# Ternary weight quantisation on VectorE during setup: fused threshold-and-scale per group, buffer aliases, and the order of setup work

A Trainium2 kernel in raw Bass, reviewed for correctness before it was run.

## The reference

~~~python
import numpy as np
import jax
import jax.numpy as jnp
def _softmax(x, axis=-1):
    return jax.nn.softmax(x, axis=axis)
def _gelu(x):
    return jax.nn.gelu(x, approximate=True)
def _silu(x):
    return jax.nn.silu(x)
def _sigmoid(x):
    return jax.nn.sigmoid(x)
def _layernorm(x, axis=-1, eps=1e-05):
    m = jnp.mean(x, axis=axis, keepdims=True)
    v = jnp.var(x, axis=axis, keepdims=True)
    return (x - m) / jnp.sqrt(v + eps)
def _scatter_add(tgt, idx, src, axis=0):
    return tgt.at[idx].add(src)
def _segment_sum(src, seg, n):
    return jax.ops.segment_sum(src, seg, n)
kernel_name = 'mk_macaron_d2_jaxref_r8_c91a48'
def setup_inputs(seed: int=0):
    np.random.seed(seed)
    _w = jnp.asarray
    def _L0_attn_setup():
        import math
        import jax, jax.numpy as jnp
        import numpy as np
        HEAD_DIM = 128
        NUM_HEADS = 16
        ROPE_BASE = 10000.0
        def _rope_tables(seq_len, dim, dtype):
            inv_freq = 1.0 / ROPE_BASE ** (jnp.arange(0, dim, 2, dtype=jnp.float32) / dim)
            t = jnp.arange(seq_len, dtype=jnp.float32)
            freqs = jnp.einsum('i,j->ij', t, inv_freq)
            emb = jnp.concatenate([freqs, freqs], axis=-1)
            return (jnp.cos(emb).astype(dtype), jnp.sin(emb).astype(dtype))
        def _rotate_half(x):
            x1, x2 = jnp.split(x, 2, axis=-1)
            return jnp.concatenate([-x2, x1], axis=-1)
        def _apply_rope(x, cos, sin):
            return x * cos[None, :, None, :] + _rotate_half(x) * sin[None, :, None, :]
        key = jax.random.key(seed)
        k1, k2, k3 = jax.random.split(key, 3)
        B, S, dim = (2, 256, 256)
        out_dim = (NUM_HEADS + 2 * NUM_HEADS) * HEAD_DIM
        x = jax.random.normal(k1, (B, S, dim), dtype=jnp.float32)
        w_qkv = jax.random.normal(k2, (out_dim, dim), dtype=jnp.float32) * 0.02
        w_out = jax.random.normal(k3, (dim, NUM_HEADS * HEAD_DIM), dtype=jnp.float32) * 0.02
        return {'x': x, 'w_qkv': w_qkv, 'w_out': w_out}
    _L0_attn_in = _L0_attn_setup()
    def _L0_ffn_setup():
        import jax, jax.numpy as jnp
        import numpy as np
        GROUP_SIZE = 64
        def ternary_quant(w_fp32, g=GROUP_SIZE):
            w = w_fp32.astype(jnp.bfloat16)
            w_g = w.reshape(-1, g)
            scale = jnp.clip(jnp.mean(jnp.abs(w_g), axis=-1, keepdims=True), 1e-08, None)
            q = jnp.clip(jnp.round(w_g / scale), -1, 1)
            w_hat = (q * scale).reshape(w.shape)
            return w + jax.lax.stop_gradient(w_hat - w)
        def rms_norm(x):
            eps = jnp.finfo(x.dtype).eps.astype(jnp.float32)
            xf = x.astype(jnp.float32)
            inv = jax.lax.rsqrt(jnp.mean(xf * xf, axis=-1, keepdims=True) + eps)
            return (xf * inv).astype(x.dtype)
        key = jax.random.key(seed)
        k1, k2, k3 = jax.random.split(key, 3)
        B, S, D = (2, 256, 256)
        H = 4 * D
        x = jax.random.normal(k1, (B, S, D), dtype=jnp.float32).astype(jnp.bfloat16)
        w_gate_up = jax.random.normal(k2, (2 * H, D), dtype=jnp.float32) * 0.02
        w_proj = jax.random.normal(k3, (D, H), dtype=jnp.float32) * 0.02
        return {'x': x, 'w_gate_up': w_gate_up, 'w_proj': w_proj}
    _L0_ffn_in = _L0_ffn_setup()
    def _L1_attn_setup():
        import jax, jax.numpy as jnp
        import numpy as np
        HIDDEN = 256
        GAMMA = 0.96875
        SCALE_BASE = 64
        def _xpos(x, downscale=False):
            B, L, d = x.shape
            half = d // 2
            scale_vec = (jnp.arange(0, d, 2, dtype=jnp.float32) + 0.4 * d) / (1.4 * d)
            power = jnp.arange(L, dtype=jnp.float32) / SCALE_BASE
            scale = scale_vec[None, :] ** power[:, None]
            inv_freq = 1.0 / 10000.0 ** (jnp.arange(half, dtype=jnp.float32) / half)
            sinusoid = jnp.arange(L, dtype=jnp.float32)[:, None] * inv_freq[None, :]
            sin, cos = (jnp.sin(sinusoid), jnp.cos(sinusoid))
            if downscale:
                scale = 1.0 / scale
            sin_s = jnp.repeat(sin * scale, 2, axis=-1)
            cos_s = jnp.repeat(cos * scale, 2, axis=-1)
            x1 = x[..., 0::2]
            x2 = x[..., 1::2]
            rot = jnp.stack((-x2, x1), axis=-1).reshape(x.shape)
            return x * cos_s[None] + rot * sin_s[None]
        def _decay_matrix(L):
            n = jnp.arange(L)[:, None]
            m = jnp.arange(L)[None, :]
            mask = n >= m
            D = jnp.where(mask, GAMMA ** jnp.maximum(n - m, 0).astype(jnp.float32), 0.0)
            return D
        key = jax.random.key(seed)
        kx, kq, kk, kv = jax.random.split(key, 4)
        B, S, H = (4, 256, HIDDEN)
        X = jax.random.normal(kx, (B, S, H), dtype=jnp.float32)
        W_Q = jax.random.normal(kq, (H, H), dtype=jnp.float32) / H
        W_K = jax.random.normal(kk, (H, H), dtype=jnp.float32) / H
        W_V = jax.random.normal(kv, (H, H), dtype=jnp.float32) / H
        return {'X': X, 'W_Q': W_Q, 'W_K': W_K, 'W_V': W_V}
    _L1_attn_in = _L1_attn_setup()
    def _L1_ffn_setup():
        import jax, jax.numpy as jnp
        import numpy as np
        TOPK = 2
        key = jax.random.key(seed)
        ks = jax.random.split(key, 10)
        B, S, D = (2, 256, 256)
        E, I = (8, 128)
        ISH = 1 * I
        std = 0.02
        x = jax.random.normal(ks[0], (B, S, D), jnp.float32)
        gate_w = jax.random.normal(ks[1], (E, D), jnp.float32) * std
        gate_b = jnp.zeros((E,), jnp.float32)
        W1 = jax.random.normal(ks[2], (E, I, D), jnp.float32) * std
        W2 = jax.random.normal(ks[3], (E, D, I), jnp.float32) * std
        W3 = jax.random.normal(ks[4], (E, I, D), jnp.float32) * std
        Ws1 = jax.random.normal(ks[5], (ISH, D), jnp.float32) * std
        Ws2 = jax.random.normal(ks[6], (D, ISH), jnp.float32) * std
        Ws3 = jax.random.normal(ks[7], (ISH, D), jnp.float32) * std
        return {'x': x, 'gate_w': gate_w, 'gate_b': gate_b, 'W1': W1, 'W2': W2, 'W3': W3, 'Ws1': Ws1, 'Ws2': Ws2, 'Ws3': Ws3}
    _L1_ffn_in = _L1_ffn_setup()
    _d = {'L0_attn_x': _L0_attn_in['x'], 'L0_attn_w_qkv': _L0_attn_in['w_qkv'], 'L0_attn_w_out': _L0_attn_in['w_out'], 'L0_ffn_w_gate_up': _L0_ffn_in['w_gate_up'], 'L0_ffn_w_proj': _L0_ffn_in['w_proj'], 'L1_attn_W_Q': _L1_attn_in['W_Q'], 'L1_attn_W_K': _L1_attn_in['W_K'], 'L1_attn_W_V': _L1_attn_in['W_V'], 'L1_ffn_gate_w': _L1_ffn_in['gate_w'], 'L1_ffn_gate_b': _L1_ffn_in['gate_b'], 'L1_ffn_W1': _L1_ffn_in['W1'], 'L1_ffn_W2': _L1_ffn_in['W2'], 'L1_ffn_W3': _L1_ffn_in['W3'], 'L1_ffn_Ws1': _L1_ffn_in['Ws1'], 'L1_ffn_Ws2': _L1_ffn_in['Ws2'], 'L1_ffn_Ws3': _L1_ffn_in['Ws3']}
    _x0 = _d['L0_attn_x']
    _d['L0_attn_x'] = jax.random.normal(jax.random.fold_in(jax.random.key(seed), 1), (2, 1024, 256), dtype=_x0.dtype)
    del _x0
    return _d
def reference(L0_attn_x, L0_attn_w_qkv, L0_attn_w_out, L0_ffn_w_gate_up, L0_ffn_w_proj, L1_attn_W_Q, L1_attn_W_K, L1_attn_W_V, L1_ffn_gate_w, L1_ffn_gate_b, L1_ffn_W1, L1_ffn_W2, L1_ffn_W3, L1_ffn_Ws1, L1_ffn_Ws2, L1_ffn_Ws3):
    def _L0_attn_ref(x, w_qkv, w_out):
        import math
        import jax, jax.numpy as jnp
        import numpy as np
        HEAD_DIM = 128
        NUM_HEADS = 16
        ROPE_BASE = 10000.0
        def _rope_tables(seq_len, dim, dtype):
            inv_freq = 1.0 / ROPE_BASE ** (jnp.arange(0, dim, 2, dtype=jnp.float32) / dim)
            t = jnp.arange(seq_len, dtype=jnp.float32)
            freqs = jnp.einsum('i,j->ij', t, inv_freq)
            emb = jnp.concatenate([freqs, freqs], axis=-1)
            return (jnp.cos(emb).astype(dtype), jnp.sin(emb).astype(dtype))
        def _rotate_half(x):
            x1, x2 = jnp.split(x, 2, axis=-1)
            return jnp.concatenate([-x2, x1], axis=-1)
        def _apply_rope(x, cos, sin):
            return x * cos[None, :, None, :] + _rotate_half(x) * sin[None, :, None, :]
        B, S, _ = x.shape
        H, D = (NUM_HEADS, HEAD_DIM)
        qkv = jnp.einsum('bsd,od->bso', x, w_qkv)
        qkv = qkv.reshape(B, S, 3 * H, D)
        q = qkv[:, :, :H, :]
        k = qkv[:, :, H:2 * H, :]
        v = qkv[:, :, 2 * H:, :]
        cos, sin = _rope_tables(S, D, x.dtype)
        q = _apply_rope(q, cos, sin)
        k = _apply_rope(k, cos, sin)
        scale = 1.0 / math.sqrt(D)
        logits = jnp.einsum('bqhd,bkhd->bhqk', q, k) * scale
        attn = jax.nn.softmax(logits.astype(jnp.float32), axis=-1).astype(logits.dtype)
        out = jnp.einsum('bhqk,bkhd->bqhd', attn, v)
        out = out.reshape(B, S, H * D)
        return jnp.einsum('bso,do->bsd', out, w_out)
    def _L0_ffn_ref(x, w_gate_up, w_proj):
        import jax, jax.numpy as jnp
        import numpy as np
        GROUP_SIZE = 64
        def ternary_quant(w_fp32, g=GROUP_SIZE):
            w = w_fp32.astype(jnp.bfloat16)
            w_g = w.reshape(-1, g)
            scale = jnp.clip(jnp.mean(jnp.abs(w_g), axis=-1, keepdims=True), 1e-08, None)
            q = jnp.clip(jnp.round(w_g / scale), -1, 1)
            w_hat = (q * scale).reshape(w.shape)
            return w + jax.lax.stop_gradient(w_hat - w)
        def rms_norm(x):
            eps = jnp.finfo(x.dtype).eps.astype(jnp.float32)
            xf = x.astype(jnp.float32)
            inv = jax.lax.rsqrt(jnp.mean(xf * xf, axis=-1, keepdims=True) + eps)
            return (xf * inv).astype(x.dtype)
        wq_gu = ternary_quant(w_gate_up)
        gu = jnp.einsum('bsd,hd->bsh', x, wq_gu)
        gate, up = jnp.split(gu, 2, axis=-1)
        h = jax.nn.silu(gate) * up
        hn = rms_norm(h)
        wq_p = ternary_quant(w_proj)
        return jnp.einsum('bsh,dh->bsd', hn, wq_p)
    def _L1_attn_ref(X, W_Q, W_K, W_V):
        import jax, jax.numpy as jnp
        import numpy as np
        HIDDEN = 256
        GAMMA = 0.96875
        SCALE_BASE = 64
        def _xpos(x, downscale=False):
            B, L, d = x.shape
            half = d // 2
            scale_vec = (jnp.arange(0, d, 2, dtype=jnp.float32) + 0.4 * d) / (1.4 * d)
            power = jnp.arange(L, dtype=jnp.float32) / SCALE_BASE
            scale = scale_vec[None, :] ** power[:, None]
            inv_freq = 1.0 / 10000.0 ** (jnp.arange(half, dtype=jnp.float32) / half)
            sinusoid = jnp.arange(L, dtype=jnp.float32)[:, None] * inv_freq[None, :]
            sin, cos = (jnp.sin(sinusoid), jnp.cos(sinusoid))
            if downscale:
                scale = 1.0 / scale
            sin_s = jnp.repeat(sin * scale, 2, axis=-1)
            cos_s = jnp.repeat(cos * scale, 2, axis=-1)
            x1 = x[..., 0::2]
            x2 = x[..., 1::2]
            rot = jnp.stack((-x2, x1), axis=-1).reshape(x.shape)
            return x * cos_s[None] + rot * sin_s[None]
        def _decay_matrix(L):
            n = jnp.arange(L)[:, None]
            m = jnp.arange(L)[None, :]
            mask = n >= m
            D = jnp.where(mask, GAMMA ** jnp.maximum(n - m, 0).astype(jnp.float32), 0.0)
            return D
        B, S, H = X.shape
        Q = _xpos(X @ W_Q)
        K = _xpos(X @ W_K, downscale=True)
        V = X @ W_V
        D = _decay_matrix(S)
        att = jnp.einsum('bnh,bmh->bnm', Q, K) * D[None]
        return att @ V
    def _L1_ffn_ref(x, gate_w, gate_b, W1, W2, W3, Ws1, Ws2, Ws3):
        import jax, jax.numpy as jnp
        import numpy as np
        TOPK = 2
        B, S, D = x.shape
        xt = x.reshape(-1, D)
        T = xt.shape[0]
        E = gate_w.shape[0]
        logits = xt @ gate_w.T
        scores = jax.nn.softmax(logits.astype(jnp.float32), axis=-1)
        biased = scores + gate_b
        _, idx = jax.lax.top_k(biased, TOPK)
        weights = jnp.take_along_axis(scores, idx, axis=1).astype(x.dtype)
        dw = jnp.zeros((T, E), x.dtype).at[jnp.arange(T)[:, None], idx].add(weights)
        h = jax.nn.silu(jnp.einsum('td,eid->tei', xt, W1)) * jnp.einsum('td,eid->tei', xt, W3)
        y = jnp.einsum('tei,edi,te->td', h, W2, dw)
        z = jax.nn.silu(xt @ Ws1.T) * (xt @ Ws3.T) @ Ws2.T
        return (y + z).reshape(B, S, D)
    x = L0_attn_x
    x = x + 0.5 * _L0_ffn_ref(_layernorm(x, axis=-1), L0_ffn_w_gate_up, L0_ffn_w_proj)
    x = x + _L0_attn_ref(_layernorm(x, axis=-1), L0_attn_w_qkv, L0_attn_w_out)
    x = x + 0.5 * _L0_ffn_ref(_layernorm(x, axis=-1), L0_ffn_w_gate_up, L0_ffn_w_proj)
    x = x + 0.5 * _L1_ffn_ref(_layernorm(x, axis=-1), L1_ffn_gate_w, L1_ffn_gate_b, L1_ffn_W1, L1_ffn_W2, L1_ffn_W3, L1_ffn_Ws1, L1_ffn_Ws2, L1_ffn_Ws3)
    x = x + _L1_attn_ref(_layernorm(x, axis=-1), L1_attn_W_Q, L1_attn_W_K, L1_attn_W_V)
    x = x + 0.5 * _L1_ffn_ref(_layernorm(x, axis=-1), L1_ffn_gate_w, L1_ffn_gate_b, L1_ffn_W1, L1_ffn_W2, L1_ffn_W3, L1_ffn_Ws1, L1_ffn_Ws2, L1_ffn_Ws3)
    return x
_drawn_inputs = setup_inputs
def setup_inputs(seed=0):
    import zlib
    import numpy as np
    out = dict(_drawn_inputs(seed))
    spreads = {'L1_ffn_gate_b': (0.0, 0.8)}
    factors = {'L0_attn_w_qkv': 6.049,
     'L0_attn_w_out': 6.131,
     'L1_attn_W_Q': 4.063,
     'L1_attn_W_K': 4.008,
     'L1_attn_W_V': 4.024,
     'L1_ffn_gate_w': 8.0,
     'L1_ffn_W1': 8.0,
     'L1_ffn_W2': 8.0,
     'L1_ffn_W3': 8.0,
     'L1_ffn_Ws1': 5.248,
     'L1_ffn_Ws2': 5.156,
     'L1_ffn_Ws3': 5.153}
    for name, (base, spread) in spreads.items():
        noise = np.random.default_rng([zlib.crc32(name.encode()), seed]).standard_normal(out[name].shape)
        drawn = base * np.exp(spread * noise) if base else spread * noise
        out[name] = jnp.asarray(drawn.astype(out[name].dtype))
    for name, factor in factors.items():
        out[name] = (out[name] * factor).astype(out[name].dtype)
    return out
~~~

## The kernel before

This version passed the check below.

Parts that the change does not touch are left out, as marked.

~~~python
import math
import numpy as np
import concourse.bass as bass
from concourse import mybir
from concourse.alu_op_type import AluOpType as ALU
B, S, D = 2, 1024, 256
P = 128
TT = S // P
DC = D // P
HALF = 512
NHALF = S // HALF
TPH = HALF // P
HEADS, HD = 16, 128
PAIRS = HEADS // 2
FF = 4 * D
FT = FF // P
GROUP = 64
NE, EI = 8, 128
NX = NE + 1
GAMMA, SCALE_BASE = 0.96875, 64
LN_EPS = 1e-5
RMS_EPS = float(np.finfo(np.float32).eps)
SM_SCALE = 1.0 / math.sqrt(HD)
# ... lines 24 to 55 left out
def build_program(nc, x, w_qkv, w_out, w_gu, w_proj, W_Q, W_K, W_V, gate_w, gate_b, W1, W2, W3, Ws1, Ws2, Ws3,
                  t_rope, t_xpos, t_decay, t_small, t_ident, out):
    f32, f32r, bf16 = mybir.dt.float32, mybir.dt.float32r, mybir.dt.bfloat16
    ACT = mybir.ActivationFunctionType
    AX = mybir.AxisListType.X
    base = -(-nc.sbuf_base // 32) * 32
    place = {"at": base}
    size_of = {f32: 4, f32r: 4, bf16: 2}
    def sb(name, shape, dt):
        n = size_of[dt]
        for s in shape[1:]:
            n *= s
        t = nc.alloc_sbuf_tensor_at(name, list(shape), dt, offset=place["at"])
        place["at"] += -(-n // 32) * 32
        return t
    ident = sb("ident", [P, P], f32)
    identb = sb("identb", [P, P], bf16)
    small = sb("small", [P, 32], f32)
    X = sb("X", [P, TT, D], f32)
    xT_hi = sb("xT_hi", [P, DC, S], f32r)
    xT_lo = sb("xT_lo", [P, DC, S], f32r)
    WguT = sb("WguT", [P, DC, 2 * FF], f32r)
    WpT = sb("WpT", [P, FT, D], f32r)
    gwT_hi = sb("gwT_hi", [P, DC, NE], f32r)
    gwT_lo = sb("gwT_lo", [P, DC, NE], f32r)
    gb = sb("gb", [P, NE], f32)
    stats = sb("stats", [P, TT, 6], f32)
    mean = sb("mean", [P, TT], f32)
    dev = sb("dev", [P, TT], f32)
    ve = sb("ve", [P, TT], f32)
    rstd = sb("rstd", [P, TT], f32)
    moe_raw = sb("moe_raw", [P, 2, 3, D], f32)
    XN = sb("XN", [P, TT, D], f32)
    phase0 = place["at"]
    LAG = 4
    ones = small[:, 0:1]
    rank = small[:, 1:1 + NE]
    neg_half = small[:, 16:16 + TT]
    place["at"] = phase0
    NG_GU, NG_P = 2 * FF * D // P // GROUP, D * FF // P // GROUP
    raw_gu = sb("raw_gu", [P, NG_GU, GROUP], f32)
    raw_p = sb("raw_p", [P, NG_P, GROUP], f32)
    gw_raw = sb("gw_raw", [NE, D], f32)
    NG = NG_GU + NG_P
    q_w = sb("q_w", [P, NG, GROUP], bf16)
    q_abs = sb("q_abs", [P, NG, GROUP], bf16)
    q_sign = sb("q_sign", [P, NG, GROUP], bf16)
    q_mask = sb("q_mask", [P, NG, GROUP], bf16)
    q_size = q_mask
    q_what = q_abs
    q_diff = q_sign
    q_out = sb("q_out", [P, NG, GROUP], bf16)
    q_sum = sb("q_sum", [P, NG], f32)
    q_scale = sb("q_scale", [P, NG], bf16)
    q_scale2 = sb("q_scale2", [P, NG], bf16)
    q_thr = sb("q_thr", [P, NG], f32)
    top_setup = place["at"]
    place["at"] = phase0
    ff_s = sb("ff_s", [P, 2, HALF], f32)
    ff_h = sb("ff_h", [P, 2, HALF], f32)
    hT_hi = sb("hT_hi", [P, NHALF, FT, HALF], f32r)
    hT_lo = sb("hT_lo", [P, NHALF, FT, HALF], f32r)
    ff_sq = sb("ff_sq", [P, 2, HALF], f32)
    sq_sum = sb("sq_sum", [P, NHALF, 2, HALF], f32)
    ms4 = sb("ms4", [P, TT], f32)
    inv05 = sb("inv05", [P, TT], f32)
    top_ffn = place["at"]
    place["at"] = phase0
    lgT = sb("lgT", [NE, S], f32)
    mo_s = sb("mo_s", [P, 2, HALF], f32)
    mo_h = sb("mo_h", [P, 2, HALF], f32)
    mT_hi = sb("mT_hi", [P, LAG, S], f32r)
    mT_lo = sb("mT_lo", [P, LAG, S], f32r)
    ro = [sb(f"ro{i}", [P, TT, NE], f32) for i in range(15)]
    rs_ = [sb(f"rs{i}", [P, TT], f32) for i in range(7)]
    dw05 = sb("dw05", [P, TT, NE], f32)
    low_moe = place["at"]
    place["at"] = top_ffn
    w13_hi = sb("w13_hi", [P, LAG, 2, DC, EI], f32r)
    w13_lo = sb("w13_lo", [P, LAG, 2, DC, EI], f32r)
    w2_hi = sb("w2_hi", [P, LAG, D], f32r)
    w2_lo = sb("w2_lo", [P, LAG, D], f32r)
    top_moe = place["at"]
    place["at"] = phase0
    ra_ = sb("ra_", [P, 2, HALF], f32)
    rb_ = sb("rb_", [P, 2, HALF], f32)
    rq_hi = sb("rq_hi", [P, 2, DC, S], f32r)
    rq_lo = sb("rq_lo", [P, 2, DC, S], f32r)
    rv_hi = sb("rv_hi", [P, TT, D], f32r)
    rv_lo = sb("rv_lo", [P, TT, D], f32r)
    place["at"] = max(place["at"], low_moe)
    r_hi = sb("r_hi", [P, 3, DC, D], f32r)
    r_lo = sb("r_lo", [P, 3, DC, D], f32r)
    r_rot_hi = sb("r_rot_hi", [P, 2, DC, D], f32r)
    r_rot_lo = sb("r_rot_lo", [P, 2, DC, D], f32r)
    r_raw = sb("r_raw", [P, 3, DC, D], f32)
    assert low_moe <= place["at"] <= top_ffn
    xpos_at = place["at"] = top_moe
    xpos = sb("xpos", [P, 4, DC, S], f32)
    decay = sb("decay", [P, S], f32)
    top_ret = place["at"]
# ... lines 157 to 196 left out
    FFN_X = [0, TT + HEADS * TT]
    ATT_X = TT
    MOE_X = [FFN_X[1] + TT, FFN_X[1] + TT + NX * TT + TT]
    RET_X = MOE_X[0] + NX * TT
    X_ALL = MOE_X[1] + NX * TT
    LN_X = [FFN_X[0], ATT_X, FFN_X[1], MOE_X[0], RET_X, MOE_X[1]]
    NLN = len(LN_X)
# ... lines 204 to 207 left out
    LN_BANKS = {(1, 1): (0, 1), (2, 0): (0, 1)}
    SLOTS = 2 * TT
    FIRST = 2
    MIDDLE = {2: ("v", 2), 3: ("qk", 1, 2), 4: ("qk", 1, 3), 5: ("qk", 1, 0), 6: ("op", 0), 7: ("op", 1), 8: ("qk", 1, 1),
              9: ("op", 2), 10: ("qk", 0, 2), 11: ("op", 3), 12: ("qk", 0, 3), 13: ("qk", 0, 0), 14: ("op", 4), 15: ("op", 5),
              16: ("qk", 0, 1), 17: ("op", 6)}
    BEHIND_PV = {3: ("wo", 0), 7: ("wT", 1), 9: ("wT", 0), 11: ("wT", 2)}
    END = {17: [("v", 0), ("op", 7)]}
    PRE = [("wT", 1), ("wT", 0), ("wT", 2), ("qk", 0, 2), ("qk", 0, 0), ("v", 0), ("qk", 0, 3), ("qk", 0, 1)]
    PRE_BANK = [0, 1, 7, 2, 3, 7, 4, 5]
    PRE_QK = [item for item in PRE if item[0] == "qk"]
    PRE_EARLY = 2
    QK_ORDER = [("qk", 1, k) for k in (2, 3, 0, 1)] + [("qk", 0, k) for k in (2, 3, 0, 1)]
    PV_AT = {3 + 2 * w: w for w in range(SLOTS // 2)}
# ... lines 222 to 234 left out
    N_SIDE, N_SIDE_LAST = len(place), len(place_last)
    N_OUT = SLOTS // 2
    N_SPLIT, N_SPLIT_LAST = (sum(i[0] in ("wo", "wT", "v") for i in p) for p in (place, place_last))
    PRE_SPLIT = 4
    from contextlib import ExitStack
    ctx = ExitStack()
    with ctx:
        def signal(name, per_b=0, per_pair=0):
            return Signal(ctx.enter_context(nc.semaphore(name)), per_b + per_pair * PAIRS, per_pair)
        two_banks = [ctx.enter_context(nc.psum_tensor(f"banks{i}", [P, 2 * HALF], f32)) for i in range(4)]
        bank = [two_banks[i // 2][:, (i % 2) * HALF:(i % 2 + 1) * HALF] for i in range(8)]
        consts_in = signal("consts_in")
        QUANT = [(0, NG_GU // 2), (NG_GU // 2, NG_GU), (NG_GU, NG)]
        w_in, w_abs, w_bf16, w_sign, quant_step = (
            [signal(f"{n}{i}") for i in range(len(QUANT))] for n in ("w_in", "w_abs", "w_bf16", "w_sign", "quant_step"))
        N_QUANT = 9
# ... lines 251 to 256 left out
        N_LN_STEPS = 6
# ... lines 258 to 261 left out
        NS = NHALF * FT
# ... lines 263 to 280 left out
        RS = TPH + 2 * TPH
# ... lines 282 to 297 left out
        SETUP_GU = [(c, r0) for r0 in range(0, 2 * FT, 4) for c in range(DC)]
        SETUP_BANK = [0, 1, 3, 4]
        N_GU = len(SETUP_GU)
        N_WP = FT // 2
        N_SETUP_ACT, N_SETUP_V = 1 + N_GU + N_WP // 2, N_WP // 2
        N_ROUTER = 20
        LN_GROUPS = NHALF * DC
        UPS = ([(e, half) for half in range(NHALF) for e in range(3)] + [(e, half) for e in range(3, NX - 2) for half in range(NHALF)]
               + [(e, half) for half in range(NHALF) for e in (NX - 2, NX - 1)])
        up_no = {u: i for i, u in enumerate(UPS)}
        DOWNS = {(3, 0): [(0, 0)], (3, 1): [(0, 1), (1, 0)], (4, 0): [(1, 1)], (4, 1): [(2, 0), (2, 1)],
                 (5, 0): [(3, 0)], (5, 1): [(3, 1), (4, 0)], (6, 0): [(4, 1)], (6, 1): [(5, 0), (5, 1)],
                 (7, 0): [(6, 0)], (8, 0): [(7, 0)], (7, 1): [(8, 0), (6, 1)], (8, 1): [(7, 1), (8, 1)]}
        WEIGHTS_AFTER = {(0, 1): 4, (1, 1): 5, (3, 0): 6, (4, 1): 7, (6, 0): 8}
        DOWN_SEQ = [d for u in UPS for d in DOWNS.get(u, [])]
        down_no = {d: i for i, d in enumerate(DOWN_SEQ)}
        assert sorted(DOWN_SEQ) == sorted(UPS)
        RET_QK = [(m, oc, half) for half in range(NHALF) for m in range(2) for oc in range(DC)]
        MIX_BANK = [4, 5, 6, 7, 4, 5, 2, 3]
        RET_STEPS = [(nh, mt, max(0, mt - nh * TPH) * P) for nh in range(NHALF) for mt in range((nh + 1) * TPH)]
# ... lines 318 to 321 left out
        def _(sp):
            sp.dma_start(ident[:], t_ident).then_inc(consts_in.sem, 16)
            sp.dma_start(small[:], t_small).then_inc(consts_in.sem, 16)
            for i in range(2):
                sp.dma_start(raw_gu[:, i * NG_GU // 2:(i + 1) * NG_GU // 2].rearrange("p (r g) k -> p r (g k)", r=FT),
                             w_gu[i * FF:(i + 1) * FF].rearrange("(r p) d -> p r d", p=P)).then_inc(w_in[i].sem, 16)
            sp.dma_start(x_stage[:], x[0].rearrange("(t p) d -> p t d", p=P)).then_inc(x_in.sem, 16)
            sp.dma_start(raw_p[:].rearrange("p (r g) k -> p r (g k)", r=DC),
                         w_proj.rearrange("(r p) h -> p r h", p=P)).then_inc(w_in[2].sem, 16)
# ... lines 331 to 352 left out
            with sp.Fori(0, B) as b:
# ... lines 354 to 380 left out
                sp.wait_ge(x_added.sem, x_added.at(b, MOE_X[1]))
                sp.dma_start(x_stage[:], x[B - 1].rearrange("(t p) d -> p t d", p=P)).then_inc(x_in.sem, 16)
                for e in range(3, NX):
                    load_expert(b, 1, e)
                sp.wait_ge(x_out.sem, x_out.at(b, 2 * 16))
                load_expert(b, 0, 0)
                load_expert(b, 0, 1)
            sp.wait_ge(x_in.sem, x_in.at(B, 16))
            for arrived in moe_in:
                sp.wait_ge(arrived.sem, arrived.at(B, 48))
        @block.gpsimd
        def _(pool):
# ... lines 393 to 397 left out
            with pool.Fori(0, B) as b:
                def ffn(f, l):
                    def sum_squares(s):
# ... lines 401 to 405 left out
                        nc.gpsimd.tensor_tensor(sq_sum[:, half, ht % 2, :], sq_sum[:, half, (ht - 1) % 2, :], ff_sq[:, s % 2, :],
                                                ALU.add).then_inc(sq_added.sem, 1)
                    def rsqrt_rms(t):
                        n = f * TT + t
# ... lines 410 to 422 left out
                def rope_sine(j0, pair, k):
# ... lines 424 to 427 left out
                    nc.gpsimd.tensor_tensor(rp_b[:, j0 % 2, :], rp_s[:, j0 % 2, :], rope[:, 1, half * HALF:(half + 1) * HALF],
                                            ALU.mult).then_inc(rope_b.sem, 1)
                def rope_step(j0, cos_made, pair, r, k):
                    i, half = j0 % 2, k % 2
                    rope_sine(j0, pair, k)
                    pool.wait_ge(rope_b.sem, rope_b.at(b, j0 + 1, pair))
                    pool.wait_ge(misc_read.sem, misc_read.at(b, cos_made, pair))
                    nc.gpsimd.tensor_tensor(rp_q[:, i, :], rp_a[:, i, :], rp_b[:, i, :], ALU.add).then_inc(rope_sum.sem, 1)
                    pool.wait_ge(qk_hi.sem, qk_hi.at(b, j0 + 1, pair))
                    part = QK_hi[:, r, k // 2, half * HALF:(half + 1) * HALF]
                    nc.gpsimd.tensor_tensor(QK_lo[:, r, k // 2, half * HALF:(half + 1) * HALF], rp_q[:, i, :], fl(part),
                                            ALU.subtract).then_inc(qk_lo.sem, 1)
                def attention_pair(n, last):
                    work = place_last if last else place
# ... lines 442 to 452 left out
                def experts(m, l):
                    rsqrt_ln(b, l, 1)
                    for i, (e, half) in enumerate(UPS):
# ... lines 456 to 460 left out
                        nc.gpsimd.tensor_tensor(mT_lo[:, e % LAG, cols], mo_h[:, i % 2, :], fl(mT_hi[:, e % LAG, cols]),
                                                ALU.subtract).then_inc(mo_lo_done.sem, 1)
                def retention(l):
                    rsqrt_ln(b, l, 1)
                    for k, (m, oc, half) in enumerate(RET_QK):
                        pool.wait_ge(r_qhi.sem, r_qhi.at(b, k + 1))
                        cols = slice(half * HALF, (half + 1) * HALF)
                        nc.gpsimd.tensor_tensor(rq_lo[:, m, oc, cols], ra_[:, k % 2, :], fl(rq_hi[:, m, oc, cols]),
                                                ALU.subtract).then_inc(r_qlo.sem, 1)
                    for i, (nh, mt, c0) in enumerate(RET_STEPS):
                        if i == TPH + 2:
# ... lines 472 to 475 left out
                        nc.gpsimd.tensor_tensor(at_lo[:, mt, c0:], ra_[:, 0, c0:], fl(at_hi[:, mt, c0:]),
                                                ALU.subtract).then_inc(r_atlo[0].sem, 1)
                ffn(0, 0)
                rsqrt_ln(b, 1, 1)
# ... lines 480 to 486 left out
        def _(act):
            copy = ACT.Copy
            for i, (g0, g1) in enumerate(QUANT):
                raw = raw_gu[:, g0:g1, :] if i < 2 else raw_p[:]
                act.wait_ge(w_in[i].sem, 16)
                nc.scalar.activation(q_abs[:, g0:g1, :], raw, ACT.Abs).then_inc(w_abs[i].sem, 1)
            for i, (g0, g1) in enumerate(QUANT):
                raw = raw_gu[:, g0:g1, :] if i < 2 else raw_p[:]
                nc.scalar.activation(q_sign[:, g0:g1, :], raw, ACT.Sign).then_inc(w_sign[i].sem, 1)
                nc.scalar.activation(q_w[:, g0:g1, :], raw, copy).then_inc(w_bf16[i].sem, 1)
            def ln_hi(b, l, half):
                for c in range(DC):
# ... lines 499 to 514 left out
            with act.Fori(0, B) as b:
# ... lines 516 to 656 left out
                def experts(m, l):
# ... lines 658 to 690 left out
                    ln_hi(b, l + 1, 0)
                def retention_weights_hi(part):
                    act.wait_ge(ret_in.sem, ret_in.at(b, 16 * 3))
                    nc.scalar.activation(r_hi[:, part].rearrange("p c o -> p (c o)"), r_raw[:, part].rearrange("p c o -> p (c o)"),
                                         copy).then_inc(r_hi_done.sem, 1)
                def retention_weights_rotated(part):
                    act.wait_ge(r_lo_done.sem, r_lo_done.at(b, 2))
                    of, to = ((r_hi, r_rot_hi), (r_lo, r_rot_lo))[part]
# ... lines 699 to 740 left out
        @block.vector
        def _(dve):
            nc.disable_value_cache = True
            def ln_statistics(b, l, t):
                if 0 < l < NLN:
                    dve.wait_ge(x_added.sem, x_added.at(b, x_final(l, t)))
                nc.vector.bn_stats(stats[:, t, :], (X if 0 < l < NLN else x_stage)[:, t, :]).then_inc(ln_stats.sem, 1)
            def ln_variance(b, l, half):
                step = [(NHALF * l + half) * N_LN_STEPS]
                tiles = slice(half * TPH, (half + 1) * TPH)
                def done(ins):
                    step[0] += 1
                    ins.then_inc(ln_step.sem, 1)
                def joined():
                    dve.wait_ge(ln_step.sem, ln_step.at(b, step[0]))
                mean_e, m2_e, mean_o, m2_o = (stats[:, tiles, i] for i in (1, 2, 4, 5))
                mean_, dev_, ve_ = (x[:, tiles] for x in (mean, dev, ve))
                dve.wait_ge(ln_stats.sem, ln_stats.at(b, l * TT + (half + 1) * TPH))
                done(nc.vector.tensor_tensor(mean_, mean_e, mean_o, ALU.add))
                done(nc.vector.tensor_tensor(dev_, mean_e, mean_o, ALU.subtract))
                done(nc.vector.tensor_tensor(ve_, m2_e, m2_o, ALU.add))
                joined()
                done(nc.vector.tensor_scalar(mean_, mean_, 0.5, None, ALU.mult))
                done(nc.vector.scalar_tensor_tensor(dev_, dev_, 0.25, dev_, ALU.mult, ALU.mult))
                done(nc.vector.tensor_scalar(ve_, ve_, 1.0 / D, LN_EPS, ALU.mult, ALU.add))
                joined()
                nc.vector.tensor_tensor(ve_, ve_, dev_, ALU.add).then_inc(ln_var.sem, 1)
            def ln_normalise(b, l, half):
                dve.wait_ge(ln_rstd.sem, ln_rstd.at(b, NHALF * l + half + 1))
                for t in range(half * TPH, (half + 1) * TPH):
                    nc.vector.tensor_scalar(XN[:, t, :], (X if 0 < l < NLN else x_stage)[:, t, :], mean[:, t:t + 1], rstd[:, t:t + 1],
                                            ALU.subtract, ALU.mult).then_inc(xn_ready.sem, 1)
            def ln_lo(b, l, half):
                cols = slice(half * HALF, (half + 1) * HALF)
                for c in range(DC):
                    dve.wait_ge(xT_hi_done.sem, xT_hi_done.at(b, l * LN_GROUPS + half * DC + c + 1))
                    nc.vector.tensor_tensor(xT_lo[:, c, cols], bank[LN_BANKS.get((l, half), (6, 7))[c]], fl(xT_hi[:, c, cols]),
                                            ALU.subtract).then_inc(xT_done.sem, 1)
            def part(i, n, q):
                if n:
                    dve.wait_ge(quant_step[i].sem, n)
                return q[:, QUANT[i][0]:QUANT[i][1]]
            def over_groups(q):
                return q.unsqueeze(2).broadcast_to([P, q.shape[1], GROUP])
            for i in range(len(QUANT)):
                dve.wait_ge(w_abs[i].sem, 1)
                nc.vector.tensor_reduce(part(i, 0, q_sum), part(i, 0, q_abs), AX, ALU.add).then_inc(quant_step[i].sem, 1)
            for i in range(len(QUANT)):
                nc.vector.tensor_scalar(part(i, 0, q_scale), part(i, 1, q_sum), 1.0 / GROUP, None, ALU.mult).then_inc(quant_step[i].sem, 1)
            for i in range(len(QUANT)):
                nc.vector.tensor_scalar(part(i, 0, q_scale2), part(i, 2, q_scale), 1e-8, None, ALU.max).then_inc(quant_step[i].sem, 1)
            for i in range(len(QUANT)):
                nc.vector.tensor_scalar(part(i, 0, q_thr), part(i, 3, q_scale2), 0.5 + 1 / 512, None, ALU.mult).then_inc(quant_step[i].sem, 1)
            dve.wait_ge(x_in.sem, 16)
            for t in range(TPH):
                ln_statistics(0, 0, t)
            ln_variance(0, 0, 0)
            for i in range(len(QUANT)):
                nc.vector.tensor_tensor(part(i, 0, q_mask), part(i, 0, q_abs), over_groups(part(i, 4, q_thr)), ALU.is_gt).then_inc(quant_step[i].sem, 1)
            ln_normalise(0, 0, 0)
            for i in range(len(QUANT)):
                nc.vector.tensor_tensor(part(i, 0, q_size), part(i, 5, q_mask), over_groups(part(i, 0, q_scale2)),
                                        ALU.mult).then_inc(quant_step[i].sem, 1)
            dve.wait_ge(setup_copied.sem, 1)
            nc.vector.tensor_tensor(gwT_lo[:].rearrange("p c e -> p (c e)"), bank[2][:, 0:DC * NE],
                                    fl(gwT_hi[:].rearrange("p c e -> p (c e)")), ALU.subtract).then_inc(gw_split.sem, 1)
            ln_lo(0, 0, 0)
            for i in range(len(QUANT)):
                dve.wait_ge(w_sign[i].sem, 1)
                nc.vector.tensor_tensor(part(i, 0, q_what), part(i, 6, q_size), part(i, 0, q_sign), ALU.mult).then_inc(quant_step[i].sem, 1)
            for i in range(len(QUANT)):
                dve.wait_ge(w_bf16[i].sem, 1)
                nc.vector.tensor_tensor(part(i, 0, q_diff), part(i, 7, q_what), part(i, 0, q_w), ALU.subtract).then_inc(quant_step[i].sem, 1)
            for i in range(len(QUANT)):
                nc.vector.tensor_tensor(part(i, 0, q_out), part(i, 0, q_w), part(i, 8, q_diff), ALU.add).then_inc(quant_step[i].sem, 1)
            for i in range(0, N_WP, 2):
                dve.wait_ge(setup_T.sem, 1 + N_GU + i + 1)
                nc.vector.tensor_copy(WpT[:, 2 * i:2 * i + 2, :].rearrange("p a d -> p (a d)"),
                                      bank[SETUP_BANK[i]].bitcast(bf16)[:, 0:HALF]).then_inc(setup_copied_v.sem, 1)
            with dve.Fori(0, B) as b:
                def expert_weights_lo(m, e):
                    n = 2 * (m * NX + e)
                    dve.wait_ge(mo_whi.sem, mo_whi.at(b, n + 1))
                    nc.vector.tensor_tensor(w13_lo[:, e % LAG].rearrange("p a c i -> p (a c i)"), bank[6],
                                            fl(w13_hi[:, e % LAG].rearrange("p a c i -> p (a c i)")), ALU.subtract).then_inc(mo_wlo.sem, 1)
                    dve.wait_ge(mo_whi.sem, mo_whi.at(b, n + 2))
                    nc.vector.tensor_tensor(w2_lo[:, e % LAG, :], bank[7][:, 0:D], fl(w2_hi[:, e % LAG, :]),
                                            ALU.subtract).then_inc(mo_wlo.sem, 1)
                def ffn(f, l):
                    def product(s):
                        g = f * NS + s
                        dve.wait_ge(up_ready.sem, up_ready.at(b, g + 1))
                        dve.wait_ge(silu_done.sem, silu_done.at(b, g + 1))
                        if s >= 2:
                            dve.wait_ge(h_sq_done.sem, h_sq_done.at(b, g - 1))
                            dve.wait_ge(h_lo_done.sem, h_lo_done.at(b, g - 1))
                        nc.vector.tensor_tensor(ff_h[:, s % 2, :], bank[2 * (s % 2) + 1], ff_s[:, s % 2, :],
                                                ALU.mult).then_inc(h_ready.sem, 1)
                    def lo(s):
                        dve.wait_ge(h_hi_done.sem, h_hi_done.at(b, f * NS + s + 1))
                        nc.vector.tensor_tensor(hT_lo[:, s // FT, s % FT, :], ff_h[:, s % 2, :], fl(hT_hi[:, s // FT, s % FT, :]),
                                                ALU.subtract).then_inc(h_lo_done.sem, 1)
                    def mean_square(t):
                        n = f * TT + t
                        dve.wait_ge(down_ready.sem, down_ready.at(b, n + 1))
                        nc.vector.tensor_scalar(ms4[:, t:t + 1], bank[4 + t % 2][:, D:D + 1], 4.0 / FF, 4 * RMS_EPS,
                                                ALU.mult, ALU.add).then_inc(ms_ready.sem, 1)
                    def add(t):
                        n = f * TT + t
                        dve.wait_ge(inv_ready.sem, inv_ready.at(b, n + 1))
                        if f == 0 and t == 0:
                            dve.wait_ge(rope_in.sem, rope_in.at(b, 16))
                        nc.vector.scalar_tensor_tensor(X[:, t, :], bank[4 + t % 2][:, 0:D], inv05[:, t:t + 1],
                                                       X[:, t, :] if f else x_stage[:, t, :],
                                                       ALU.mult, ALU.add).then_inc(x_added.sem, 1)
                        ln_statistics(b, l + 1, t)
                    def down(half):
                        for t in range(half * TPH, (half + 1) * TPH):
                            mean_square(t)
                            add(t)
                            if f == 1 and t == TPH + 1:
                                expert_weights_lo(0, 1)
                    ln_variance(b, l, 1)
                    for s in range(NS):
                        product(s)
# ... lines 866 to 885 left out
                def second_part(made, pair, src, item):
# ... lines 887 to 891 left out
                    else:
                        to, of = (x[:, 2 * item[1]:2 * item[1] + 2, :].rearrange("p t o -> p (t o)") for x in (V_lo, V_hi))
                    nc.vector.tensor_tensor(to, src, fl(of), ALU.subtract).then_inc(misc_read.sem, 1)
                def v_lo(count, pair, i):
                    dve.wait_ge(v_hi_done.sem, v_hi_done.at(b, count, pair))
                    to, of = (x[:, 2 * i:2 * i + 2, :].rearrange("p t o -> p (t o)") for x in (V_lo, V_hi))
                    nc.vector.tensor_tensor(to, bank[6], fl(of), ALU.subtract).then_inc(v_lo_done.sem, 1)
                def rope_cos(j0, pair, k, src):
                    half = k % 2
# ... lines 901 to 903 left out
                    nc.vector.tensor_tensor(rp_a[:, j0 % 2, :], src, rope[:, 0, half * HALF:(half + 1) * HALF],
                                            ALU.mult).then_inc(misc_read.sem, 1)
                def maximum(z, n):
                    q = z % SLOTS
# ... lines 908 to 910 left out
                    dve.wait_ge(max_done.sem, max_done.at(b, z + 1, n))
                    nc.vector.tensor_scalar(nbias[:, q:q + 1], nmax[:, q:q + 1], SM_SCALE, None, ALU.mult).then_inc(bias_done.sem, 1)
                def sum_inverse(z, n):
                    q = z % SLOTS
                    dve.wait_ge(exp_done.sem, exp_done.at(b, z + 1, n))
                    nc.vector.reciprocal(rinv[:, q:q + 1], rsum[:, q:q + 1]).then_inc(rinv_done.sem, 1)
                def probs_lo(z, n):
                    for g in range(2):
                        dve.wait_ge(pT_hi_done.sem, pT_hi_done.at(b, 2 * z + g + 1, n))
                        part = (slice(None), z // 2 % 2, slice(4 * g, 4 * g + 4), slice(z % 2 * P, (z % 2 + 1) * P))
                        nc.vector.tensor_tensor(PT_lo[part], bank[4 + g].rearrange("p (k q) -> p k q", k=4),
                                                fl(PT_hi[part]), ALU.subtract).then_inc(pT_lo_done.sem, 1)
                def add_head(w, ready, n, last):
                    dve.wait_ge(misc_ready.sem, misc_ready.at(b, ready, n))
                    dve.wait_ge(rinv_done.sem, rinv_done.at(b, 2 * w + 2, n))
                    for j in range(2):
# ... lines 927 to 929 left out
                        nc.vector.scalar_tensor_tensor(X[:, t, :], bank[7][:, j * D:(j + 1) * D], rinv[:, q:q + 1],
                                                       X[:, t, :], ALU.mult, ALU.add).then_inc(x_added.sem, 1)
                        if last and q >= TT:
                            ln_statistics(b, 2, t)
                def attention_pair(n, last):
# ... lines 935 to 942 left out
                    for z in range(FIRST, SLOTS + FIRST):
# ... lines 944 to 951 left out
                        if z in PV_AT:
                            w = PV_AT[z]
                            dve.wait_ge(o_hi_done.sem, o_hi_done.at(b, w + 1, n))
                            nc.vector.tensor_tensor(O_lo[:, w % 2, :], bank[6][:, 0:2 * P], fl(O_hi[:, w % 2, :]),
                                                    ALU.subtract).then_inc(o_lo_done.sem, 1)
                        if z == SLOTS - 1 and last:
                            ln_variance(b, 2, 0)
# ... lines 959 to 970 left out
                def attention():
# ... lines 972 to 977 left out
                    def rope_add(j):
                        dve.wait_ge(misc_read.sem, misc_read.at(b, PRE.index(PRE_QK[j]) + 1))
                        dve.wait_ge(rope_b.sem, rope_b.at(b, j + 1))
                        if j >= 2:
                            dve.wait_ge(qk_lo.sem, qk_lo.at(b, j - 1))
                        nc.vector.tensor_tensor(rp_q[:, j % 2, :], rp_a[:, j % 2, :], rp_b[:, j % 2, :], ALU.add).then_inc(rope_sum.sem, 1)
                    def rope_lo(j):
                        _, r, k = PRE_QK[j]
                        part = (slice(None), r, k // 2, slice(k % 2 * HALF, (k % 2 + 1) * HALF))
                        dve.wait_ge(qk_hi.sem, qk_hi.at(b, j + 1))
                        nc.vector.tensor_tensor(QK_lo[part], rp_q[:, j % 2, :], fl(QK_hi[part]), ALU.subtract).then_inc(qk_lo.sem, 1)
                    ln_variance(b, 1, 1)
                    ahead(2)
# ... lines 991 to 1060 left out
                def experts(m, l):
                    def product(e, half):
# ... lines 1063 to 1068 left out
                        nc.vector.tensor_tensor(mo_h[:, i % 2, :], bank[2 * (i % 2) + 1], mo_s[:, i % 2, :],
                                                ALU.mult).then_inc(mo_h_ready.sem, 1)
                    def add(e, half):
                        n = 2 * down_no[e, half]
                        for i in range(2):
                            dve.wait_ge(mo_down.sem, mo_down.at(b, m * NX * TT // 2 + n + i + 1))
                            for j in range(2):
# ... lines 1076 to 1079 left out
                                nc.vector.scalar_tensor_tensor(X[:, t, :], bank[4 + i % 2][:, j * D:(j + 1) * D], weight, X[:, t, :],
                                                               ALU.mult, ALU.add).then_inc(x_added.sem, 1)
                                if m == 0 and e == NX - 1:
                                    ln_statistics(b, l + 1, t)
                    ln_variance(b, l, 1)
                    for e, half in UPS:
# ... lines 1086 to 1097 left out
                        for to_add in DOWNS.get((e, half), []):
# ... lines 1099 to 1103 left out
                            if to_add == (NX - 1, 0):
                                if m:
                                    dve.wait_ge(x_in.sem, x_in.at(b, 2 * 16))
                                    for t in range(TPH):
                                        ln_statistics(b, l + 1, t)
# ... lines 1109 to 1111 left out
                        if (e, half) == (NX - 2, 1):
                            ln_normalise(b, l + 1, 0)
                def retention_weights_lo(part):
                    dve.wait_ge(r_hi_done.sem, r_hi_done.at(b, part + 1))
                    nc.vector.tensor_tensor(r_lo[:, part].rearrange("p c o -> p (c o)"), r_raw[:, part].rearrange("p c o -> p (c o)"),
                                            fl(r_hi[:, part].rearrange("p c o -> p (c o)")), ALU.subtract).then_inc(r_lo_done.sem, 1)
                def retention(l):
                    def rotate(k):
# ... lines 1120 to 1122 left out
                        if k >= 2:
                            dve.wait_ge(r_qlo.sem, r_qlo.at(b, k - 1))
                        nc.vector.tensor_tensor(ra_[:, i, :], bank[2 * i], xpos[:, 2 * m, oc, cols], ALU.mult).then_inc(r_a_done.sem, 1)
                        dve.wait_ge(r_b_ready.sem, r_b_ready.at(b, k + 1))
                        if k >= 2:
                            dve.wait_ge(r_sum.sem, r_sum.at(b, k - 1))
                        nc.vector.tensor_tensor(rb_[:, i, :], bank[2 * i + 1], xpos[:, 2 * m + 1, oc, cols], ALU.mult).then_inc(r_b_done.sem, 1)
                        dve.wait_ge(r_b_done.sem, r_b_done.at(b, k + 1))
                        nc.vector.tensor_tensor(ra_[:, i, :], ra_[:, i, :], rb_[:, i, :], ALU.add).then_inc(r_sum.sem, 1)
                    def v_lo(t):
                        dve.wait_ge(r_vhi.sem, r_vhi.at(b, t + 1))
                        nc.vector.tensor_tensor(rv_lo[:, t, :], bank[4 + t % 4][:, 0:D], fl(rv_hi[:, t, :]), ALU.subtract).then_inc(r_vlo.sem, 1)
                    def decayed(i):
                        nh, mt, c0 = RET_STEPS[i]
# ... lines 1137 to 1142 left out
                        nc.vector.tensor_tensor(ra_[:, i % 2, c0:], bank[i % 4][:, c0:], decay[:, j0:j0 + HALF - c0],
                                                ALU.mult).then_inc(r_decayed.sem, 1)
                    def scores_lo(i):
                        nh, mt, c0 = RET_STEPS[i]
                        dve.wait_ge(r_athi.sem, r_athi.at(b, i + 1))
                        nc.vector.tensor_tensor(at_lo[:, mt, c0:], ra_[:, 1, c0:], fl(at_hi[:, mt, c0:]),
                                                ALU.subtract).then_inc(r_atlo[1].sem, 1)
                    def add(t):
                        dve.wait_ge(r_out.sem, r_out.at(b, t + 1))
                        nc.vector.tensor_tensor(X[:, t, :], bank[MIX_BANK[t]][:, 0:D], X[:, t, :], ALU.add).then_inc(x_added.sem, 1)
                        ln_statistics(b, l + 1, t)
                    ln_variance(b, l, 1)
# ... lines 1155 to 1198 left out
        def _(pe):
# ... lines 1200 to 1219 left out
            for i, (c, r0) in enumerate(SETUP_GU):
                pe.wait_ge(quant_step[r0 // FT].sem, N_QUANT)
                if i >= 4:
                    pe.wait_ge(setup_copied.sem, 1 + i - 3)
# ... lines 1224 to 1226 left out
                last.then_inc(setup_T.sem, 1)
            pe.wait_ge(quant_step[2].sem, N_QUANT)
            for i in range(N_WP):
                pe.wait_ge(setup_copied.sem, 1 + N_GU - N_WP + i + 1)
# ... lines 1231 to 1236 left out
            with pe.Fori(0, B) as b:
# ... lines 1238 to 1328 left out
                QK_READY = {0: 3, TPH: 4, TT: 7, TT + TPH: 8, SLOTS: 8 + 3}
# ... lines 1330 to 1340 left out
                def transpose_probs(z, n):
                    pe.wait_ge(exp_done.sem, exp_done.at(b, z + 1, n))
                    for g in range(2):
                        if z == 0:
                            pe.wait_ge(misc_read.sem, misc_read.at(b, len(PRE)))
                        else:
                            pe.wait_ge(pT_lo_done.sem, pT_lo_done.at(b, 2 * (z - 1) + g + 1, n))
# ... lines 1348 to 1351 left out
                def attention_pair(n, last):
                    work = place_last if last else place
                    def side_work(item):
                        at, _, outs = work[item]
                        pe.wait_ge(misc_read.sem, misc_read.at(b, len(PRE) + at - outs, n))
                        pe.wait_ge(x_added.sem, x_added.at(b, ATT_X + 2 * outs, n))
                        if item[0] == "wo":
# ... lines 1359 to 1370 left out
                    def times_v(w):
# ... lines 1372 to 1374 left out
                        else:
                            pe.wait_ge(v_lo_done.sem, v_lo_done.at(b, 2, n))
                            pe.wait_ge(misc_read.sem, misc_read.at(b, len(PRE) + 1, n))
                        for kt in range(TT):
                            if kt % 4 == 0:
# ... lines 1380 to 1443 left out
                def experts(m, l):
# ... lines 1445 to 1461 left out
                    def down(e, half):
                        n = 2 * down_no[e, half]
                        pe.wait_ge(mo_lo_done.sem, mo_lo_done.at(b, m * len(UPS) + up_no[e, half] + 1))
                        for i in range(2):
                            if n:
# ... lines 1467 to 1585 left out
NAMES = ["L0_attn_x", "L0_attn_w_qkv", "L0_attn_w_out", "L0_ffn_w_gate_up", "L0_ffn_w_proj", "L1_attn_W_Q", "L1_attn_W_K",
         "L1_attn_W_V", "L1_ffn_gate_w", "L1_ffn_gate_b", "L1_ffn_W1", "L1_ffn_W2", "L1_ffn_W3", "L1_ffn_Ws1", "L1_ffn_Ws2",
         "L1_ffn_Ws3"]
def kernel(**inputs):
# ... lines 1590 to 1593 left out
    for name, a in [(n, inputs[n]) for n in NAMES] + list(shape_tables().items()):
        a = np.ascontiguousarray(a)
        arrays[f"in_{name}"] = a
        args.append(nc.dram_tensor(f"in_{name}", a.shape, mybir.dt.from_np(a.dtype), kind="ExternalInput").ap())
    args.append(nc.dram_tensor("out_x", (B, S, D), mybir.dt.float32, kind="ExternalOutput").ap())
# ... lines 1599 to 1602 left out
~~~

## The change

The two full-size broadcast passes that build the mask and the scaled magnitude are replaced by one `tensor_scalar` per group. It compares with the group's threshold and multiplies by the group's scale, with both taken as per-partition fp32 scalars. An fp32 copy of the scale, `q_unit`, makes the two scalars share a dtype, and the magnitude is written in place over `q_abs`. The first layer-norm statistics also move ahead of the third weight part, and the gate/up parts are finished before the projection part so that TensorE can start transposing sooner.

~~~diff
--- before.py
+++ after.py
@@ -99,16 +99,16 @@
     NG = NG_GU + NG_P
     q_w = sb("q_w", [P, NG, GROUP], bf16)
     q_abs = sb("q_abs", [P, NG, GROUP], bf16)
     q_sign = sb("q_sign", [P, NG, GROUP], bf16)
-    q_mask = sb("q_mask", [P, NG, GROUP], bf16)
-    q_size = q_mask
-    q_what = q_abs
+    q_what = sb("q_what", [P, NG, GROUP], bf16)
+    q_size = q_abs
     q_diff = q_sign
     q_out = sb("q_out", [P, NG, GROUP], bf16)
     q_sum = sb("q_sum", [P, NG], f32)
     q_scale = sb("q_scale", [P, NG], bf16)
     q_scale2 = sb("q_scale2", [P, NG], bf16)
+    q_unit = sb("q_unit", [P, NG], f32)
     q_thr = sb("q_thr", [P, NG], f32)
     top_setup = place["at"]
     place["at"] = phase0
     ff_s = sb("ff_s", [P, 2, HALF], f32)
@@ -782,38 +782,49 @@
                 return q[:, QUANT[i][0]:QUANT[i][1]]
             def over_groups(q):
                 return q.unsqueeze(2).broadcast_to([P, q.shape[1], GROUP])
             for i in range(len(QUANT)):
+                if i == 2:
+                    dve.wait_ge(x_in.sem, 16)
+                    for t in range(TPH):
+                        ln_statistics(0, 0, t)
+                    ln_variance(0, 0, 0)
                 dve.wait_ge(w_abs[i].sem, 1)
                 nc.vector.tensor_reduce(part(i, 0, q_sum), part(i, 0, q_abs), AX, ALU.add).then_inc(quant_step[i].sem, 1)
             for i in range(len(QUANT)):
                 nc.vector.tensor_scalar(part(i, 0, q_scale), part(i, 1, q_sum), 1.0 / GROUP, None, ALU.mult).then_inc(quant_step[i].sem, 1)
             for i in range(len(QUANT)):
                 nc.vector.tensor_scalar(part(i, 0, q_scale2), part(i, 2, q_scale), 1e-8, None, ALU.max).then_inc(quant_step[i].sem, 1)
             for i in range(len(QUANT)):
                 nc.vector.tensor_scalar(part(i, 0, q_thr), part(i, 3, q_scale2), 0.5 + 1 / 512, None, ALU.mult).then_inc(quant_step[i].sem, 1)
-            dve.wait_ge(x_in.sem, 16)
-            for t in range(TPH):
-                ln_statistics(0, 0, t)
-            ln_variance(0, 0, 0)
             for i in range(len(QUANT)):
-                nc.vector.tensor_tensor(part(i, 0, q_mask), part(i, 0, q_abs), over_groups(part(i, 4, q_thr)), ALU.is_gt).then_inc(quant_step[i].sem, 1)
+                nc.vector.tensor_copy(part(i, 0, q_unit), part(i, 0, q_scale2)).then_inc(quant_step[i].sem, 1)
             ln_normalise(0, 0, 0)
-            for i in range(len(QUANT)):
-                nc.vector.tensor_tensor(part(i, 0, q_size), part(i, 5, q_mask), over_groups(part(i, 0, q_scale2)),
-                                        ALU.mult).then_inc(quant_step[i].sem, 1)
+            def sizes(i):
+                dve.wait_ge(quant_step[i].sem, 5)
+                for g in range(*QUANT[i]):
+                    last = nc.vector.tensor_scalar(q_size[:, g, :], q_abs[:, g, :], q_thr[:, g:g + 1], q_unit[:, g:g + 1], ALU.is_gt, ALU.mult)
+                last.then_inc(quant_step[i].sem, 1)
+            def signed(i):
+                dve.wait_ge(w_sign[i].sem, 1)
+                nc.vector.tensor_tensor(part(i, 0, q_what), part(i, 6, q_size), part(i, 0, q_sign), ALU.mult).then_inc(quant_step[i].sem, 1)
+            def difference(i):
+                dve.wait_ge(w_bf16[i].sem, 1)
+                nc.vector.tensor_tensor(part(i, 0, q_diff), part(i, 7, q_what), part(i, 0, q_w), ALU.subtract).then_inc(quant_step[i].sem, 1)
+            def straight_through(i):
+                nc.vector.tensor_tensor(part(i, 0, q_out), part(i, 0, q_w), part(i, 8, q_diff), ALU.add).then_inc(quant_step[i].sem, 1)
+            sizes(0)
             dve.wait_ge(setup_copied.sem, 1)
             nc.vector.tensor_tensor(gwT_lo[:].rearrange("p c e -> p (c e)"), bank[2][:, 0:DC * NE],
                                     fl(gwT_hi[:].rearrange("p c e -> p (c e)")), ALU.subtract).then_inc(gw_split.sem, 1)
+            sizes(1)
             ln_lo(0, 0, 0)
-            for i in range(len(QUANT)):
-                dve.wait_ge(w_sign[i].sem, 1)
-                nc.vector.tensor_tensor(part(i, 0, q_what), part(i, 6, q_size), part(i, 0, q_sign), ALU.mult).then_inc(quant_step[i].sem, 1)
-            for i in range(len(QUANT)):
-                dve.wait_ge(w_bf16[i].sem, 1)
-                nc.vector.tensor_tensor(part(i, 0, q_diff), part(i, 7, q_what), part(i, 0, q_w), ALU.subtract).then_inc(quant_step[i].sem, 1)
-            for i in range(len(QUANT)):
-                nc.vector.tensor_tensor(part(i, 0, q_out), part(i, 0, q_w), part(i, 8, q_diff), ALU.add).then_inc(quant_step[i].sem, 1)
+            for stage in (signed, difference, straight_through):
+                for i in range(2):
+                    stage(i)
+            sizes(2)
+            for stage in (signed, difference, straight_through):
+                stage(2)
             for i in range(0, N_WP, 2):
                 dve.wait_ge(setup_T.sem, 1 + N_GU + i + 1)
                 nc.vector.tensor_copy(WpT[:, 2 * i:2 * i + 2, :].rearrange("p a d -> p (a d)"),
                                       bank[SETUP_BANK[i]].bitcast(bf16)[:, 0:HALF]).then_inc(setup_copied_v.sem, 1)
~~~

## The check

The check is the build for the chip, then a run in the instruction-level simulator with its race detector on. The run must end, and the outputs must be finite and agree with the reference within bounds. The ways it can end:

A. it passes
B. a data race: two accesses to the same memory (SBUF, PSUM or DRAM) that nothing orders, a PSUM bank conflict among them
C. a semaphore race: a wait that different increments can meet, or an increment or clear that is not ordered with a wait and can change what the wait sees
D. deadlock or hang: instructions wait on each other for ever, whether the build finds the cycle, the simulator stops, or the run times out
E. NaN or inf turns up in an output or on the way
F. wrong values: finite, but they differ from the reference by more than the check allows
G. a read of memory that was never written or still holds another tile's data, or an access out of bounds
H. the build refuses the kernel: no space, an operand or instruction that the hardware rules do not allow, or a check of the builder such as low-precision accumulation
I. the chip stops the program with an error

## The review, before the run

**Semaphore counts.** `quant_step[i]` must still reach `N_QUANT = 9`. The steps per part are now sum 1, scale 2, scale2 3, threshold 4, `q_unit` copy 5, sizes 6 (only `last.then_inc`), signed 7, difference 8, straight-through 9. TensorE waits for 9 on parts 0 and 1 in the `SETUP_GU` loop (`r0 // FT` is 0 or 1) and on part 2 afterwards. The count is right, and all increments come from VectorE in program order.

**Least trusted place: `sizes`.** It issues 32 instructions for each part, and only the last one increments. `signed` then waits for 6 through `part(i, 6, q_size)` and reads all 32 groups. This relies on VectorE finishing in order. The Trainium skill's TensorE page calls the VectorE queue strict FIFO, and an increment attached to an engine instruction fires at its completion. The 31 earlier writes are therefore covered. TensorE setup already uses the same `last.then_inc(setup_T.sem, 1)` form.

**Same-engine reads after writes.** The skill's VectorE page says the drain does not protect a `[P,1]` statistic read by the next operation. `sizes` opens with `dve.wait_ge(quant_step[i].sem, 5)`, which covers `q_thr` (4) and `q_unit` (5). The copy into `q_unit` reads `q_scale2` without its own wait. The threshold loop has already waited for 3 on every part through `part(i, 3, q_scale2)`, so this is safe.

**Aliases.**
- `q_size = q_abs`: the in-place write follows ScalarE's write through `w_abs[i]`. It follows the `tensor_reduce` read through the wait for 5. Source and destination addresses are identical, so no shifted overlap arises.
- `q_what` now has its own buffer, so `signed` no longer writes over `q_abs`.
- `q_diff = q_sign`: `difference` waits for 7, so `signed` has finished reading the sign.
- `q_w` is guarded by `w_bf16[i]` before its first read, and `straight_through` runs after that wait.

**Space and overlays.** `NG` is 64 + 32 = 96, so `q_unit` adds 384 bytes. The setup region grows from 88192 to 88576 bytes past `phase0`. It already passed `top_ffn` (86080) into `w13_hi`; now `q_thr` covers 88192 to 88576 there. `top_moe` is at 110656, so the setup region stays below `xpos`. Expert weights are written well after TensorE has waited for all three parts to reach 9, which orders them after every read of `q_thr` and `q_unit`. FFN buffers that reuse `q_w`, `q_abs` and `q_out` are ordered the same way. The placement lines that consume `top_setup` are not shown, which leaves a small risk.

**Moved layer norm.** `x_in >= 16` still precedes the statistics of `x_stage`. `ln_variance(0, 0, 0)` runs exactly once with the same `ln_step` numbers. `ln_normalise` still waits for `ln_rstd`. Moving this work ahead of `w_abs[2]` creates no cycle, because the `x_stage` load depends on nothing VectorE does.

**Deadlock.** VectorE still does normalise, then `gwT_lo`, then `ln_lo`, then the final quantisation steps, then the `WpT` copies. The order of events that other engines wait for is preserved. Parts 0 and 1 reach 9 before part 2, which matches TensorE's order. ScalarE's quantisation loops wait only for DMA.

**Operands and indices.** `q_abs[:, g, :]` is `[128, 64]` bf16, and `q_thr[:, g:g+1]` and `q_unit[:, g:g+1]` are `[128, 1]` fp32. The skill requires two pointer scalars of one instruction to share a dtype, and they do. `range(*QUANT[i])` gives global group indices 0–31, 32–63 and 64–95, so each group is written once and none is missed.

**Numerics.** `(abs > thr) * unit` yields 0 or the bf16 scale held exactly in fp32, and the bf16 store is exact. This equals the old mask times scale. The sign, difference and straight-through arithmetic is unchanged.

Chances: A 88%, B 4%, C 1%, D 1%, E 1%, F 2%, G 1%, H 2%, I 0%.

Forecast: A.

## The result

The version passed the check.

## Which parts matter

Each of these was run through the same check:

- the change without its part at lines 786 to 786 (from `dve.wait_ge(w_abs[i].sem, 1)`) of the kernel before: deadlocked ("DeadlockException: Deadlock detected! / simulate(): machine quiescent with 46 timeline(s) still parked — deadlock: /   core 0 I-10006: parked on DeviceAcquire { device: Engine { engine: PE, component: WAIT_STAGE }, role: OTHER, parts: DeviceParts { mask: 65535, mode: 0 } }")
- the change without its part at lines 807 to 815 (from `ln_lo(0, 0, 0)`) of the kernel before: deadlocked ("DeadlockException: Deadlock detected! / simulate(): machine quiescent with 49 timeline(s) still parked — deadlock: /   core 0 I-1196: parked on SemWait { wait: SyncWait { sync_type: semaphore, id: 118, ant_name: Some("setup_T"), wait_mode: sem_ge_imm, wait_value: Some(2), wait_reg: None }, receive_overhead_ns: 8 }")

## Why

The change holds because every step it replaced or moved still has one producer, a count its readers can reach, and a place ahead of those readers.

**Moved layer norm.** In VectorE's order, the block under `if i == 2:` comes first and `ln_normalise(0, 0, 0)` follows the scale and threshold loops. `ln_normalise` opens with `dve.wait_ge(ln_rstd.sem, ...)` for value 1. VectorE's own `ln_variance(0, 0, 0)` is an earlier link in that chain, through `ln_var`; the lines that raise `ln_rstd` are left out.

The run without the inserted block, with the old copy still deleted, deadlocked. The code explains it: the statistics are then issued nowhere, and VectorE halts at `ln_normalise`. The printed entry shows only a PE `WAIT_STAGE` acquire, so it does not itself name that wait.

**The count to 9.** Per part the steps are sum, scale, scale2, threshold, copy to `q_unit`, sizes, signed, difference and straight-through. That makes nine increments against `N_QUANT = 9`.

The second run put back the old loops at lines 807 to 815 and lost the new tail. In code order, `sizes(0)` comes first, then `ln_lo`, then the old loop over all parts with `part(i, 6, q_size)`. Part 0 passes and reaches 7. The next part whose `sizes` call is gone stands at 5 while VectorE waits for its 6: part 1, or part 2 if `sizes(1)` survived the removal.

The `sizes` call that would raise that count to 6 is not issued, and every later increment of it stands behind the wait. On its own stream TensorE must pass `pe.wait_ge(quant_step[r0 // FT].sem, N_QUANT)` before it increments `setup_T` for the first gate/up group, and part 0 has only 7. The printed wait for `setup_T` at 2 agrees: it needs that increment, which never comes.

**Thirty-two writes, one increment.** `sizes` increments only through `last.then_inc`. VectorE runs in order, so the last group's completion stands for the part, and `signed` waits for 6. An increment on every group would have let that wait pass after one group (not run).

**Scalars.** `dve.wait_ge(quant_step[i].sem, 5)` covers both the `q_thr` and `q_unit` writes. A wait for 4 would leave the `q_unit` read unguarded (not run). `q_unit` is needed because `q_scale2` is bf16 and `q_thr` is fp32. The Trainium skill's page "VectorE: DVE Perf Modes" requires two `[P, 1]` scalars of one instruction to share a dtype.

**In-place magnitude.** With `q_size = q_abs` each element is read and written at one address. The wait for 5 also places the write after the `tensor_reduce` of the same part. `q_what` has its own buffer, and `q_diff` overwrites `q_sign` only after 7.

**Values.** The comparison gives 0 or 1. Multiplying by an fp32 copy of a bf16 scale and storing bf16 is exact, so the result matches the old mask times scale.

**Not settled.** Both partial runs dropped one half of a coupled edit. They show that the pieces belong together; they do not show that any single wait is the tightest one needed. Whether the change is faster was not shown. The lines that use `top_setup` are left out; the pass speaks for the placement.

## On a chip

The skill's page "VectorE: DVE Perf Modes" says the drain between VectorE instructions does not make a same-engine read-after-write safe, so on a chip the reads of `q_thr`, `q_unit` and the 32 group results rest on the waits for 5 and 6 and, for the 31 groups without an increment, on in-order completion. Nothing shown measures that last point on silicon, and no chip run is shown.

## The review in hindsight

The forecast was right. The deciding step was the recount: "sum 1, scale 2, scale2 3, threshold 4, `q_unit` copy 5, sizes 6 (only `last.then_inc`), signed 7, difference 8, straight-through 9", set against TensorE's waits for 9. The second partial run bears this out from the other side: with `sizes` calls missing, the chain stops short and the run deadlocks.

The statement that `ln_variance(0, 0, 0)` "runs exactly once" is the one the first partial run tests, since there it runs zero times.

The place it trusted least, the single increment over 32 instructions in `sizes`, rests on VectorE's in-order execution, and the full version passed with the race detector on. Its check that the `q_unit` copy is covered by the earlier wait for 3 is also sound: `part(i, 3, q_scale2)` in the threshold loop waits on every part before the copy loop starts.

The byte counts for the setup region agree with the declarations: 88192 before, 88576 after, against `top_moe` at 110656. No real flaw stands out.

## What to carry to other kernels

When a step moves or several loops are split into per-part helpers, check that each step is issued exactly once for every part, then recount the semaphore from 1 to the value its readers wait for. In both partial runs here, work was deleted in one place and not supplied in another, and the result was a deadlock. When one wide instruction becomes many narrow ones, check that later wait values still mean the same stage; a single increment on the last of them relies on the earlier ones having completed by then, which DMAs, for one, do not promise. If two per-partition scalars feed one VectorE instruction, give them the same dtype and wait for both writers.
